# A change to a kernel

A Trainium2 kernel in raw Bass. Each change is traced through the code before it is run; then its result is given, and at the end why.

## The inputs

From the reference program:

~~~python
kernel_name = 'mk_lm_tower_d2_tok_ids4096_r4_b8214f'
~~~

The reference program's inputs, by name, type and shape:

~~~text
x: int32 [2, 1024]
L0_tok_dim_embedding: float32 [50257, 8]
L0_tok_compatibility: float32 [8, 8]
L0_attn_Wq: float32 [1024, 1024]
L0_attn_Wk: float32 [1024, 256]
L0_attn_Wv: float32 [1024, 256]
L0_attn_Wo: float32 [1024, 1024]
L0_ffn_W_base: float32 [1024, 1024]
L0_ffn_b_base: float32 [1024]
L0_ffn_W_router: float32 [8, 1024]
L0_ffn_A: float32 [8, 16, 1024]
L0_ffn_B: float32 [8, 1024, 16]
L1_attn_Wq: float32 [1024, 1024]
L1_attn_Wk: float32 [256, 1024]
L1_attn_Wv: float32 [256, 1024]
L1_attn_Wo: float32 [1024, 1024]
L1_ffn_A: float32 [8, 16, 1024]
L1_ffn_B: float32 [8, 1024, 16]
L1_ffn_Wr: float32 [8, 1024]
L1_ffn_br: float32 [8]
~~~

## The kernel

This version passes the check below. Parts that the changes do not touch are left out, as marked.

~~~python
from contextlib import ExitStack
from itertools import count
import concourse.bass as bass
from concourse import mybir
ALU = mybir.AluOpType
ACT = mybir.ActivationFunctionType
AX_X = mybir.AxisListType.X
F32 = mybir.dt.float32
BF16 = mybir.dt.bfloat16
I32 = mybir.dt.int32
U32 = mybir.dt.uint32
ds = bass.ds
P = 128
B = 2
T = 1024
D = 1024
NT = B * T // P
TT = T // P
KD = D // P
H = 32
# ... lines 21 to 24 left out
QK = (H + HKV) * DH
QKV = QK + HKV * DH
NQK = QK // P
SPLITS = 3
# ... lines 29 to 32 left out
NE = 8
R = 16
ER = NE * R
# ... lines 36 to 38 left out
KEEP = 128
AIM = KEEP - 3.5
# ... lines 41 to 43 left out
NS = 2 * (TT - 1)
PASSES = 5
# ... lines 46 to 55 left out
def inv_sqrt(nc, dve, x, x_half, tmp, y):
    nc.vector.tensor_scalar(y.bitcast(I32), x.bitcast(I32), -0.5, float(0x5F3759DF), ALU.mult, ALU.add)
    dve.drain()
    for _ in range(3):
        nc.vector.tensor_tensor(tmp, y, y, ALU.mult)
        dve.drain()
        nc.vector.tensor_tensor(tmp, tmp, x_half, ALU.mult)
        dve.drain()
        nc.vector.scalar_tensor_tensor(out=y, in0=tmp, scalar=1.5, in1=y, op0=ALU.add, op1=ALU.mult)
        dve.drain()
def layer_norm(nc, dve, x, stats, mv, rstd, out):
# ... lines 67 to 71 left out
    v, v_half, tmp, y = (rstd[:, k:k + 1] for k in range(4))
# ... lines 73 to 75 left out
    inv_sqrt(nc, dve, v, v_half, tmp, y)
    return nc.vector.tensor_scalar(out, x, mv[:, 0:1], y, ALU.subtract, ALU.mult)
def token_map(nc, ids, embedding, compat, const, h_dram):
    with ExitStack() as ctx:
        sb = lambda n, s, d=F32: ctx.enter_context(nc.sbuf_tensor(n, s, d))
        ps = lambda n, s: ctx.enter_context(nc.psum_tensor(n, s, F32))
        sem = lambda n: ctx.enter_context(nc.semaphore(n))
# ... lines 83 to 98 left out
        with nc.Block() as block:
            @block.gpsimd
            def _(pool):
# ... lines 102 to 109 left out
            def _(sp):
# ... lines 111 to 118 left out
            def _(dve):
# ... lines 120 to 122 left out
                nc.vector.tensor_tensor(prob[:, :, :], rows[:, :, :], top[:, :].unsqueeze(2).to_broadcast([P, NT, C]),
                                        ALU.subtract).then_inc(shifted, 1)
# ... lines 125 to 140 left out
            def _(pe):
# ... lines 142 to 161 left out
            def _(act):
# ... lines 163 to 170 left out
NUMBERS = count()
def wait_alone(eng, sem, value, met, met_value):
    if isinstance(value, int):
        eng.wait_ge(sem, value)
        return
    with eng.register(f"target_{next(NUMBERS)}") as target:
        eng.reg_mov(target, value)
        eng.wait_ge(met, met_value)
        eng.wait_ge(sem, target)
def project(nc, tag, w_in, use, w_dram, const, h_dram, qk_dram, v_dram):
    with ExitStack() as ctx:
        sb = lambda n, s, d=F32: ctx.enter_context(nc.sbuf_tensor(tag + n, s, d))
        ps = lambda n, s: ctx.enter_context(nc.psum_tensor(tag + n, s, F32))
        sem = lambda n: ctx.enter_context(nc.semaphore(tag + n))
# ... lines 185 to 193 left out
        part = sb("part", [P, 2, SPLITS * QK], BF16)
# ... lines 195 to 211 left out
        with nc.Block() as block:
            @block.sync
            def _(sp):
# ... lines 215 to 245 left out
            def _(pe):
                def row_transposes(j, par):
                    pe.wait_ge(hn_ready, j + 1)
                    if not (isinstance(j, int) and j == 0):
# ... lines 250 to 253 left out
                def qkv(j, par, n):
                    if n == 0:
                        pe.wait_ge(hT_ready, j + 1)
                    if not (isinstance(j, int) and j == 0):
# ... lines 258 to 260 left out
                    for k in range(KD):
                        if isinstance(j, int) and j == 0 and n == 0:
# ... lines 263 to 266 left out
                def qk_transposes(j, par):
                    pe.wait_ge(parts_ready, j + 1)
                    if not (isinstance(j, int) and j == 0):
                        pe.wait_ge(qkT_ready, j * NQ)
                    for t, (a, n) in enumerate(TURNS):
                        if t >= 3:
                            pe.wait_ge(qkT_ready, j * NQ + (t - 2))
                        for c in range(0, n, P):
                            m = nc.tensor.transpose(ps_qk[:, t % 3, c:c + P], part[:, par, a + c:a + c + P],
                                                    ident_b[:, :])
                        m.then_inc(qkT_done, 1)
                def step(j, par, first, last):
                    qkv(j, par, 0)
                    if not first:
# ... lines 281 to 291 left out
            def _(act):
                def row_evac(j, par):
                    act.wait_ge(hT_done, j + 1)
                    if not (isinstance(j, int) and j < 2):
# ... lines 296 to 303 left out
                def step(j, par, first, last):
                    if not first:
                        if not (isinstance(j, int) and j < 3):
# ... lines 307 to 323 left out
            def _(pool):
                def step(j, par, first, last):
                    x = rot[:, par, :]
                    hi, mid, lo = (part[:, par, k * QK:(k + 1) * QK] for k in range(SPLITS))
                    if not (isinstance(j, int) and j < 2):
# ... lines 329 to 332 left out
                    nc.gpsimd.tensor_tensor(x, x, hi, ALU.subtract)
# ... lines 334 to 336 left out
                    nc.gpsimd.tensor_tensor(lo, x, mid, ALU.subtract).then_inc(parts_ready, 1)
# ... lines 338 to 345 left out
            def _(dve):
                def norm(j, par):
                    if isinstance(j, int):
# ... lines 349 to 351 left out
                    if not (isinstance(j, int) and j < 2):
# ... lines 353 to 355 left out
                def rotate(j, par, n):
# ... lines 357 to 359 left out
                    if n == 0 and not (isinstance(j, int) and j < 2):
# ... lines 361 to 373 left out
                def step(j, par, first, last):
# ... lines 375 to 378 left out
                    if not (isinstance(j, int) and j < 2):
# ... lines 380 to 391 left out
def load_queries_keys(sp, gi, q, k, qk_dram, arrived, wait=None):
# ... lines 393 to 402 left out
def load_values(sp, gi, v, v_dram, arrived, wait=None):
# ... lines 404 to 413 left out
def attention(nc, const, qk_dram, v_dram, o_dram):
    GROUPS = B * HKV
    STEPS = 2 * G * TT
    CHUNKS = [c for i in range(TT) for c in [(i, a) for a, _ in chunks((i + 1) * P)]]
    NC = len(CHUNKS)
    with ExitStack() as ctx:
        sb = lambda n, s, d=F32: ctx.enter_context(nc.sbuf_tensor("a0_" + n, s, d))
        ps = lambda n, s: ctx.enter_context(nc.psum_tensor("a0_" + n, s, F32))
        sem = lambda n: ctx.enter_context(nc.semaphore("a0_" + n))
# ... lines 423 to 434 left out
        probT_act, probT_dve, pv_done, o_ready = sem("probT_act"), sem("probT_dve"), sem("pv_done"), sem("o_ready")
        o_out = [sem("o_out0"), sem("o_out1")]
        LOADED = 16 * 17
        def steps():
# ... lines 439 to 446 left out
        PLAN = list(steps())
        IC = 2 * G * NC
        with nc.Block() as block:
            @block.sync
            def _(sp):
# ... lines 452 to 456 left out
                def store(gi, x, it):
                    store_outputs(sp, gi, o[:, x, :, :], o_dram, o_out[x],
                                  lambda: wait_alone(sp, o_ready, it * 2 * G + (x + 1) * G, const_in, 32))
# ... lines 460 to 470 left out
            def _(pe):
                pe.wait_ge(const_ready, 1)
                with pe.Fori(0, GROUPS // 2) as it:
# ... lines 474 to 491 left out
                    def turn(s, unit, i, mine):
                        pe.wait_ge(exp_done, it * STEPS + (s + 1))
                        for n, a, w in mine:
                            if n >= 2:
                                evacuated(n - 2)
                            for c in range(0, w, P):
                                mm = nc.tensor.transpose(ps_t[:, n % 2, c:c + P], prob[:, s % 2, a + c:a + c + P],
                                                         ident[:, :])
                            mm.then_inc(t_done, 1)
                    def values(s, unit, i, mine):
                        if unit >= 2 and i == 0:
                            pe.wait_ge(o_ready, it * (2 * G) + (unit - 1))
                        for n, a, w in mine:
                            evacuated(n)
                        x = unit // G
                        for b in range(i + 1):
                            mm = nc.tensor.matmul(ps_o[:, unit % 2, i * DH:(i + 1) * DH], probT[:, s % 2, b * P:(b + 1) * P],
                                                  v[:, x, b * DH:(b + 1) * DH], start=(b == 0), stop=(b == i))
                        mm.then_inc(pv_done, 1)
                    scores(*PLAN[0])
                    scores(*PLAN[1])
                    for s in range(STEPS):
                        turn(*PLAN[s])
                        if s + 2 < STEPS:
                            scores(*PLAN[s + 2])
                        if s >= 1:
                            values(*PLAN[s - 1])
                    values(*PLAN[STEPS - 1])
            @block.scalar
            def _(act):
                with act.Fori(0, GROUPS // 2) as it:
                    def exps(s, unit, i, mine):
                        act.wait_ge(shift_ready, it * STEPS + (s + 1))
                        if s >= 2:
                            act.wait_ge(t_done, it * IC + PLAN[s - 2][3][-1][0] + 1)
                        w = (i + 1) * P
                        nc.scalar.activation(prob[:, s % 2, 0:w], ps_s[:, s % 2, 0:w], ACT.Exp, scale=SCALE,
                                             bias=shift[:, s % 16:s % 16 + 1],
                                             accum_out=total[:, unit % 2, i:i + 1]).then_inc(exp_done, 1)
# ... lines 531 to 537 left out
                    exps(*PLAN[0])
                    for s in range(STEPS):
                        if s + 1 < STEPS:
                            exps(*PLAN[s + 1])
                        evac(*PLAN[s])
            @block.vector
            def _(dve):
# ... lines 545 to 547 left out
                with dve.Fori(0, GROUPS // 2) as it:
# ... lines 549 to 563 left out
                    def normalise(unit):
                        x, m = unit // G, unit % G
                        dve.wait_ge(pv_done, it * STEPS + (unit + 1) * TT)
                        nc.vector.reciprocal(inv[:, unit % 2, :], total[:, unit % 2, :])
                        dve.drain()
                        nc.vector.tensor_tensor(o[:, x, :, m * DH:(m + 1) * DH], ps_o[:, unit % 2, 0:TT * DH].rearrange("p (i c) -> p i c", c=DH),
                                                inv[:, unit % 2, :].unsqueeze(2).to_broadcast([P, TT, DH]),
                                                ALU.mult).then_inc(o_ready, 1)
                    maxima(*PLAN[0])
                    for s in range(STEPS):
# ... lines 574 to 576 left out
                        if s % TT == 2 and s > TT:
                            normalise(s // TT - 1)
                    normalise(2 * G - 1)
def kept_attention(nc, const, qk_dram, v_dram, o_dram):
    PAIRS = B * H // 2
    PPG = G // 2
    TILES = [(m, i) for m in range(2) for i in range(TT)]
    RANKED = [(m, i) for m, i in TILES if i]
    CH = [(n, m, i, a, w) for n, (m, i, a, w) in enumerate(
        (m, i, a, w) for m, i in TILES for a, w in chunks((i + 1) * P))]
    NC = len(CH)
    with ExitStack() as ctx:
        sb = lambda n, s, d=F32: ctx.enter_context(nc.sbuf_tensor("a1_" + n, s, d))
        ps = lambda n, s: ctx.enter_context(nc.psum_tensor("a1_" + n, s, F32))
        sem = lambda n: ctx.enter_context(nc.semaphore("a1_" + n))
        ident, bias_f = sb("ident", [P, P]), sb("bias_f", [P, P])
        ident_b, bias_b = sb("ident_b", [P, P], BF16), sb("bias_b", [P, P], BF16)
        table = sb("table", [P, 4, NS])
        iota = sb("iota", [P, 8])
        q, k, v = sb("q", [P, 2, G, T], BF16), sb("k", [P, 2, T], BF16), sb("v", [P, TT * DH])
        x = sb("x", [P, 2, 2 * SEG])
        prob = sb("prob", [P, 2, 2 * SEG])
        probT = sb("probT", [P, 2, T])
        o = sb("o", [P, TT, G * DH])
        sign = sb("sign", [P, SEG], BF16)
        above = sb("above", [P, 2, T], BF16)
        below = sb("below", [P, 2, T])
        top, shift = sb("top", [P, 2, 2 * TT]), sb("shift", [P, 2, 2 * TT])
# ... lines 605 to 613 stand in the diff
        rank, nine = sb("rank", [P, NS]), sb("nine", [P, NS, 9])
        hot, pick = sb("hot", [P, NS, 8]), sb("pick", [P, NS, 8])
        limit, follow = sb("limit", [P, NS]), sb("follow", [P, NS])
        fail, failT = sb("fail", [P, 32]), sb("failT", [P, 32])
        fail2, fail2T, flag, any_flag = sb("fail2", [P, 32]), sb("fail2T", [P, 32]), sb("flag", [P, 32], I32), sb("any", [P, 1], I32)
        best, floor = sb("best", [P, 8]), sb("floor", [P, 1])
        ps_s, ps_t, ps_o = ps("ps_s", [P, 2, 2 * BANK]), ps("ps_t", [P, 3, BANK]), ps("ps_o", [P, 2 * TT, DH])
        const_in, const_ready = sem("const_in"), sem("const_ready")
        qk_in, v_in, o_out = sem("qk_in"), sem("v_in"), sem("o_out")
        s_done, x_ready = sem("s_done"), sem("x_ready")
        t_ready, signs_done = sem("t_ready"), sem("signs_done")
        exp_done, prob_ready = sem("exp_done"), sem("prob_ready")
        turn_done, probT_ready, pv_done, o_ready = sem("turn_done"), sem("probT_ready"), sem("pv_done"), sem("o_ready")
        def ps_seg(m, i):
            return m * SEG + off(i)
        def stages(s):
            return dict(score=s + 1 < PAIRS, search=0 <= s < PAIRS, keep=0 <= s - 1 < PAIRS, value=0 <= s - 2 < PAIRS)
        ALL = dict(score=True, search=True, keep=True, value=True)
        FIRST_LOOP, LOOPS = 4, (PAIRS - 6) // 2
        def over_slots(eng, slot):
# ... lines 634 to 638 left out
            for s in range(FIRST_LOOP + 2 * LOOPS, PAIRS + 2):
                slot(s, s % 2, stages(s))
        def share(seq, part, parts):
            return seq[len(seq) * part // parts:len(seq) * (part + 1) // parts]
        with nc.Block() as block:
            @block.sync
            def _(sp):
                sp.dma_start(ident[:, :], const["ident"]).then_inc(const_in, 16)
                sp.dma_start(bias_f[:, :], const["causal"]).then_inc(const_in, 16)
                sp.dma_start(table[:, :, :], const["search"].rearrange("p (a n) -> p a n", a=4)).then_inc(const_in, 16)
# ... lines 649 to 654 left out
                def group(g, ahead, more):
                    if ahead:
                        load_next(g + 1)
                    store_outputs(sp, g, o[:, :, :], o_dram, o_out,
                                  lambda: wait_alone(sp, o_ready, g * PPG + PPG, const_in, 64))
# ... lines 660 to 668 left out
            def _(pe):
                pe.wait_ge(const_ready, 1)
                def slot(s, par, st):
                    def scores(n):
                        m, i = TILES[n]
                        if n == 0 and (1 - par) == 0:
                            pe.wait_ge(qk_in, (s + 1) * 128 + 256)
                        if not (isinstance(s, int) and s < 0 and n < 2):
# ... lines 677 to 685 left out
                    def turn(n, m, i, a, w):
                        if not (isinstance(s, int) and s == 2 and n < 3):
                            pe.wait_ge(probT_ready, (s - 2) * NC + (n - 2))
                        for c in range(0, w, P):
                            at = ps_seg(m, i) + a + c
                            mm = nc.tensor.transpose(ps_t[:, n % 3, c:c + P], prob[:, par, at:at + P], ident[:, :])
                        mm.then_inc(turn_done, 1)
                    def values(n):
                        m, i = TILES[n]
                        last = [c for c in CH if c[1:3] == (m, i)][-1][0]
                        pe.wait_ge(probT_ready, (s - 2) * NC + (last + 1))
                        for b in range(i + 1):
# ... lines 698 to 731 stand in the diff
                        at, w = ps_seg(m, i), (i + 1) * P
                        if i:
                            ins = nc.scalar.activation(prob[:, y, at:at + w], x[:, y, at:at + w], ACT.Exp, scale=SCALE,
                                                       bias=shift[:, y, n:n + 1])
                        else:
                            ins = nc.scalar.activation(prob[:, y, at:at + w], x[:, y, at:at + w], ACT.Exp, scale=SCALE,
                                                       bias=shift[:, y, n:n + 1], accum_out=total[:, y, n:n + 1])
                        ins.then_inc(exp_done, 1)
                    def evac(n, m, i, a, w):
                        act.wait_ge(turn_done, (s - 2) * NC + (n + 1))
                        tile = TILES.index((m, i))
# ... lines 743 to 762 stand in the diff
                dve.wait_ge(const_in, 64)
                nc.vector.tensor_copy(ident_b[:, :], ident[:, :])
                nc.vector.tensor_copy(bias_b[:, :], bias_f[:, :]).then_inc(const_ready, 1)
                nc.vector.memset(state[:, :, :, :], AIM)
                nc.vector.memset(fail[:, :], 0.0)
                nc.vector.memset(fail2[:, :], 0.0)
                nc.vector.memset(floor[:, :], MASKED)
                dve.drain()
                quantile, per_count, keys, half_cols = (table[:, k_, :] for k_ in range(4))
                def slot(s, par, st):
                    y = 1 - par
                    t, count = state[:, par, 0, :], state[:, par, 2, :]
                    def start(z):
                        t0 = state[:, z, 0, :]
                        dve.drain()
                        for n, (m, i) in enumerate(RANKED):
                            at = ps_seg(m, i)
                            step = 1 if i == 1 else 2 if i < 4 else 4
                            nc.vector.bn_stats(stats[:, n, :], x[:, z, at:at + i * P:step])
                        nc.vector.tensor_scalar(shift[:, z, :], top[:, z, :], -SCALE, None, ALU.mult)
                        dve.drain()
                        for n in range(NS):
                            nc.vector.bn_aggr(mv[:, n, :], stats[:, n, :])
                        dve.drain()
                        nc.vector.tensor_scalar(var[:, :], mv[:, :, 1], 1e-20, None, ALU.add)
                        nc.vector.tensor_scalar(var_h[:, :], mv[:, :, 1], 1e-20, -0.5, ALU.add, ALU.mult)
                        dve.drain()
                        inv_sqrt(nc, dve, var[:, :], var_h[:, :], tmp[:, :], rs[:, :])
# ... lines 791 to 819 stand in the diff
                        nc.vector.tensor_scalar(open_[:, :], tmp[:, :], 3.6 ** 2, None, ALU.is_gt)
                        if p == 0:
                            nc.vector.scalar_tensor_tensor(out=new[:, :], in0=count, scalar=-AIM, in1=dev[:, :],
                                                           op0=ALU.add, op1=ALU.mult)
# ... lines 824 to 843 stand in the diff
                            ins.then_inc(t_ready, 1)
                    def rank_steps(n):
                        m, i = RANKED[n]
                        at, w, r = ps_seg(m, i), (i + 1) * P, n % 2
                        tl = state[:, y, 0, n:n + 1]
                        return (
                            lambda: nc.vector.tensor_scalar(above[:, r, 0:w], x[:, y, at:at + w], tl, None, ALU.is_ge,
                                                            ALU.add, accum_out=exact[:, n:n + 1]),
                            lambda: nc.vector.scalar_tensor_tensor(out=below[:, r, 0:w], in0=above[:, r, 0:w],
                                                                   scalar=MASKED, in1=x[:, y, at:at + w], op0=ALU.mult,
                                                                   op1=ALU.add),
                            lambda: nc.vector.max(nine[:, n, 1:9], below[:, r, 0:w]),
                        )
                    def rank_some(part, parts):
                        mine = share(list(range(NS)), part, parts)
                        todo = [rank_steps(n) for n in mine]
                        for c in range(len(mine) + 2):
                            for d in (2, 1, 0):
                                if 0 <= c - d < len(mine):
                                    todo[c - d][d]()
                            dve.drain()
                    def choose():
                        tl = state[:, y, 0, :]
                        nc.vector.tensor_scalar(rank[:, :], exact[:, :], -1.0, float(KEEP), ALU.mult, ALU.add)
                        nc.vector.tensor_copy(nine[:, :, 0], tl)
                        dve.drain()
                        nc.vector.tensor_tensor(hot[:, :, :], iota[:, :].unsqueeze(1).to_broadcast([P, NS, 8]),
                                                rank[:, :].unsqueeze(2).to_broadcast([P, NS, 8]), ALU.is_equal)
                        dve.drain()
                        nc.vector.tensor_tensor(pick[:, :, :], hot[:, :, :], nine[:, :, 0:8], ALU.mult)
                        dve.drain()
                        nc.vector.tensor_reduce(limit[:, :], pick[:, :, :], AX_X, ALU.add)
                        nc.vector.tensor_tensor(hot[:, :, :], hot[:, :, :], nine[:, :, 1:9], ALU.mult)
                        dve.drain()
                        nc.vector.tensor_reduce(follow[:, :], hot[:, :, :], AX_X, ALU.add)
                        dve.drain()
                        nc.vector.tensor_tensor(fail[:, 0:NS], follow[:, :], limit[:, :], ALU.is_ge)
                        dve.drain()
                        nc.vector.transpose(failT[:, :], fail[:, :])
                        dve.drain()
                        nc.vector.tensor_reduce(fail2[:, 0:1], failT[:, :], AX_X, ALU.max)
                        dve.drain()
                        nc.vector.transpose(fail2T[:, :], fail2[:, :])
                        dve.drain()
                        nc.vector.tensor_copy(flag[:, :], fail2T[:, :])
                        nc.vector.tensor_reduce(any_flag[:, :], fail2T[:, :], AX_X, ALU.max)
                        dve.drain()
# ... lines 891 to 897 left out
                    def select_exactly(n):
# ... lines 899 to 912 left out
                        nc.vector.copy_predicated(x[:, y, at:at + w], lost, floor[:, :].to_broadcast([P, w]))
                        dve.drain()
                    def keep(n):
                        m, i = TILES[n]
                        if i == 0:
                            return
                        r = RANKED.index((m, i))
                        at, w = ps_seg(m, i), (i + 1) * P
                        dve.wait_ge(exp_done, (s - 1) * (2 * TT) + (n + 1))
                        nc.vector.scalar_tensor_tensor(out=prob[:, y, at:at + w], in0=x[:, y, at:at + w],
                                                       scalar=limit[:, r:r + 1], in1=prob[:, y, at:at + w],
                                                       op0=ALU.is_ge, op1=ALU.mult,
                                                       accum_out=total[:, y, n:n + 1]).then_inc(prob_ready, 1)
                    def fetch(n):
                        m, i = TILES[n]
                        at, w = ps_seg(m, i), (i + 1) * P
# ... lines 929 to 936 stand in the diff
                                if st["keep"] and n == 1:
                                    dve.drain()
                                fetch(n - 1)
                            if st["keep"]:
                                dve.drain()
                    def normalise():
                        dve.wait_ge(pv_done, (s - 2) * (2 * TT) + 2 * TT)
                        nc.vector.reciprocal(inv[:, :], total[:, par, :])
                        dve.drain()
                        for m in range(2):
                            c = (2 * par + m) * DH
                            ins = nc.vector.tensor_tensor(
                                o[:, :, c:c + DH], ps_o[:, m * TT:(m + 1) * TT, :],
                                inv[:, m * TT:(m + 1) * TT].unsqueeze(2).to_broadcast([P, TT, DH]), ALU.mult)
                        ins.then_inc(o_ready, 1)
                    def exact_where_needed():
                        with dve.If_ne(raised(any_flag), 0):
                            wait_alone(dve, exp_done, (s - 1) * (2 * TT) + 2 * TT, const_in, 64)
                            for n in range(NS):
                                with dve.If_ne(raised(flag[:, n:n + 1]), 0):
                                    select_exactly(n)
# ... lines 958 to 986 stand in the diff
    top2 = base_dram is not None
    AR = ER + NE
    with ExitStack() as ctx:
        sb = lambda n, s, d=F32: ctx.enter_context(nc.sbuf_tensor(tag + n, s, d))
        ps = lambda n, s: ctx.enter_context(nc.psum_tensor(tag + n, s, F32))
        sem = lambda n: ctx.enter_context(nc.semaphore(tag + n))
        ident = sb("ident", [P, P])
        iota = sb("iota", [P, NE])
        wo = sb("wo", [P, KD, D])
        base = sb("base", [P, KD, D]) if top2 else None
        ar = sb("ar", [P, KD, AR])
        bT = sb("bT", [P, D])
        bias = sb("bias", [P, D if top2 else NE])
# ... lines 1000 to 1002 left out
        low, lowT = sb("low", [P, ER]), sb("lowT", [P, P])
# ... lines 1004 to 1008 left out
        part = sb("part", [P, 2])
# ... lines 1010 to 1019 left out
        with nc.Block() as block:
            @block.sync
            def _(sp):
# ... lines 1023 to 1029 left out
                sp.dma_start(bias[:, :], bias_dram.partition_broadcast(P)).then_inc(rest_in, 16)
# ... lines 1031 to 1052 left out
            def _(pe):
                def out_transposes(j, par):
                    pe.wait_ge(o_in[par], (j - par) * 8 + 16)
                    if not (isinstance(j, int) and j == 0):
# ... lines 1057 to 1060 left out
                def out_project(j, par):
                    pe.wait_ge(oT_ready, j + 1)
                    if not (isinstance(j, int) and j == 0):
                        pe.wait_ge(added, j)
                    for a, n in chunks(D):
                        for k in range(KD):
                            if isinstance(j, int) and j == 0 and a == 0:
# ... lines 1068 to 1077 left out
                def down(j, par):
                    pe.wait_ge(hT_ready, j + 1)
                    if not (isinstance(j, int) and j == 0):
# ... lines 1081 to 1085 left out
                def dense(j, par):
                    if not (isinstance(j, int) and j == 0):
# ... lines 1088 to 1092 left out
                def up(j, par):
                    pe.wait_ge(low_ready, j + 1)
                    nc.tensor.transpose(ps_l[:, 0:P], low[:, :], ident[:, :]).then_inc(lowT_done, 1)
                    if not top2 and not (isinstance(j, int) and j == 0):
# ... lines 1097 to 1102 left out
                def step(j, par, first, last):
# ... lines 1104 to 1107 left out
                    if top2:
                        if first:
# ... lines 1110 to 1121 left out
            def _(act):
# ... lines 1123 to 1127 left out
                def out_evac(j):
                    if not (isinstance(j, int) and j == 0):
                        act.wait_ge(wo_done, j)
                    evac(j, oT_done, oT, oT_ready)
                def row_evac(j):
                    if not (isinstance(j, int) and j == 0):
                        act.wait_ge(lowT_done, j)
                    evac(j, hT_done, hT, hT_ready)
                def step(j, par, first, last):
                    act.wait_ge(neg_ready, j + 1)
                    nc.scalar.activation(expd[:, :], logit[:, :], ACT.Exp, bias=neg[:, :],
                                         accum_out=total[:, :]).then_inc(exp_done, 1)
# ... lines 1140 to 1142 left out
                    if not first:
# ... lines 1144 to 1151 left out
            def _(dve):
                def residual(j, par):
# ... lines 1154 to 1157 left out
                    if not (isinstance(j, int) and j == 0):
                        dve.wait_ge(hT_done, j)
                    layer_norm(nc, dve, h[:, par, :], stats[:, :], mv[:, :], rstd[:, :], hn[:, :]).then_inc(hn_ready, 1)
                def route(j, par):
# ... lines 1162 to 1164 left out
                    else:
                        nc.vector.tensor_tensor(logit[:, :], ps_a[:, ER:AR], bias[:, 0:NE], ALU.add)
# ... lines 1167 to 1171 left out
                    if top2:
# ... lines 1173 to 1182 left out
                        nc.vector.tensor_scalar(part[:, :], best[:, 0:2], inv[:, :], LORA, ALU.mult, ALU.mult)
                        dve.drain()
                        nc.vector.tensor_scalar(one[:, :], iota[:, :], at_f[:, 0:1], part[:, 0:1], ALU.is_equal,
                                                ALU.mult)
                        nc.vector.tensor_scalar(mix[:, :], iota[:, :], at_f[:, 1:2], part[:, 1:2], ALU.is_equal,
# ... lines 1188 to 1195 left out
                    if not (isinstance(j, int) and j == 0):
                        dve.wait_ge(lowT_done, j)
                    nc.vector.tensor_tensor(low[:, :].rearrange("p (e r) -> p e r", r=R),
# ... lines 1199 to 1201 left out
                def finish(j, par):
                    if not (isinstance(j, int) and j < 2):
                        dve.wait_ge(y_out[par], (j - par) * 8)
                    if top2:
                        nc.vector.tensor_tensor(h[:, par, :], h[:, par, :], bias[:, :], ALU.add)
# ... lines 1207 to 1209 left out
                def step(j, par, first, last):
                    route(j, par)
                    if not last:
                        residual(j + 1, 1 - par)
                    finish(j, par)
                dve.wait_ge(rest_in, 16 * ab_loads)
                residual(0, 0)
                step(0, 0, True, False)
                step(1, 1, False, False)
                with dve.Fori(0, (NT - 4) // 2) as r:
                    for c in (2, 3):
                        step(r * 2 + c, c % 2, False, False)
                step(NT - 2, 0, False, False)
# ... lines 1223 to 1229 stand in the diff
    rope = np.concatenate([cos, cos, -sin, sin], axis=1).astype(np.float32)
    rope = rope.reshape(TT, P, 2 * DH).transpose(1, 0, 2).reshape(P, TT * 2 * DH)
    causal = np.where(np.arange(P)[None, :] > np.arange(P)[:, None], MASKED, 0.0).astype(np.float32)
    row = np.arange(P)[:, None]
# ... lines 1234 to 1241 stand in the diff
    iota = np.broadcast_to(np.arange(16, dtype=np.float32), (P, 16))
    return {"ident": np.eye(P, dtype=np.float32), "rope": np.ascontiguousarray(rope), "causal": causal,
            "search": np.ascontiguousarray(search), "iota": np.ascontiguousarray(iota)}
def build(nc, t, out, const, layers=9):
    dram = lambda n, s, d=F32: nc.dram_tensor(n, s, d, kind="Internal").ap()
    h0, h1 = dram("h0", (B * T, D)), dram("h1", (B * T, D))
    qk0, v0, o0 = dram("qk0", (SPLITS * QK, B * T), BF16), dram("v0", (P, HKV * NT * DH)), dram("o0", (B * T, D))
    qk1, v1, o1 = dram("qk1", (SPLITS * QK, B * T), BF16), dram("v1", (P, HKV * NT * DH)), dram("o1", (B * T, D))
    with ExitStack() as ctx:
        w_in = [ctx.enter_context(nc.semaphore(f"w_in{k}")) for k in range(KD)]
        token_map(nc, t["ids"], t["embedding"], t["compat"], const, h0)
# ... lines 1253 to 1261 left out
def dump(nc, h, out):
    with nc.sbuf_tensor("dump", [P, NT * D], F32) as x, nc.semaphore("dump_a") as a, nc.Block() as block:
        @block.sync
        def _(sp):
# ... lines 1266 to 1270 left out
def kernel(**inputs):
    import numpy as np
    import concourse.bacc as bacc
    from concourse.bass_utils import run_bass_kernel_spmd as run
    x = {k: np.asarray(v) for k, v in inputs.items()}
    arrays = {
# ... lines 1277 to 1279 left out
        "wqkv0": np.concatenate([x["L0_attn_Wq"], x["L0_attn_Wk"], x["L0_attn_Wv"]], axis=1),
        "wo0": x["L0_attn_Wo"],
        "ar0": np.concatenate([x["L0_ffn_A"].reshape(ER, D), x["L0_ffn_W_router"]], axis=0).T,
# ... lines 1283 to 1285 left out
        "wqkv1": np.concatenate([x["L1_attn_Wq"], x["L1_attn_Wk"], x["L1_attn_Wv"]], axis=0).T,
        "wo1": x["L1_attn_Wo"].T,
        "ar1": np.concatenate([x["L1_ffn_A"].reshape(ER, D), x["L1_ffn_Wr"]], axis=0).T,
# ... lines 1289 to 1294 left out
    for group, aps in ((arrays, taps), (consts, tabs)):
        for name, a in group.items():
            a = np.ascontiguousarray(a)
            feed[f"in_{name}"] = a
            aps[name] = nc.dram_tensor(f"in_{name}", a.shape, mybir.dt.from_np(a.dtype), kind="ExternalInput").ap()
# ... lines 1300 to 1303 left out
~~~

## The check

Each version is built for the chip and then run in the instruction-level simulator with its race detector on. The run must end, and the outputs must be finite and agree with the reference within bounds. A version can fail by a data race, a semaphore race, a deadlock, NaN or inf, wrong values, a read of memory that it has not written, or a refusal by the build. The simulator fills memory that was never written with NaN and refuses most reads of bytes that still belong to an earlier tile.

## Change 1, to the kernel above

~~~diff
--- before.py
+++ after.py
@@ -605,9 +605,9 @@
         total, inv = sb("total", [P, 2, 2 * TT]), sb("inv", [P, 2 * TT])
         stats, mv = sb("stats", [P, NS, 6]), sb("mv", [P, NS, 2])
         var, var_h, tmp, rs, dev = (sb(n, [P, NS]) for n in ("var", "var_h", "tmp", "rs", "dev"))
-        signs = sb("signs", [P, NS])
+        signs = sb("signs", [P, 2, NS])
         state = sb("state", [P, 2, 4, NS])
-        bracket = sb("bracket", [P, 2, 2, NS])
+        bracket = sb("bracket", [P, 2, 2, 2, NS])
         side = sb("side", [P, 2, NS], I32)
         span, new, open_ = sb("span", [P, 2, NS]), sb("new", [P, NS]), sb("open", [P, NS], I32)
         exact = sb("exact", [P, NS])
@@ -698,34 +698,41 @@
                             mm = nc.tensor.matmul(ps_o[:, n, :], probT[:, n % 2, b * P:(b + 1) * P],
                                                   v[:, b * DH:(b + 1) * DH], start=(b == 0), stop=(b == i))
                         mm.then_inc(pv_done, 1)
+                    def head_values(m):
+                        first = m * TT
+                        for n in range(first, first + TT):
+                            for c in CH:
+                                if c[1:3] == TILES[n]:
+                                    turn(*c)
+                            if n > first:
+                                values(n - 1)
+                        values(first + TT - 1)
                     if st["value"]:
                         if par == 0:
                             pe.wait_ge(v_in, (s - 2) * 8 + 16)
                         pe.wait_ge(prob_ready, (s - 2) * NS + NS)
                         if not (isinstance(s, int) and s == 2):
                             pe.wait_ge(o_ready, s - 2)
-                        for n in range(2 * TT):
-                            for c in CH:
-                                if c[1:3] == TILES[n]:
-                                    turn(*c)
-                            if n:
-                                values(n - 1)
-                        values(2 * TT - 1)
+                        head_values(0)
                     if st["score"]:
                         for n in range(2 * TT):
                             scores(n)
+                    if st["value"]:
+                        head_values(1)
                 over_slots(pe, slot)
             @block.scalar
             def _(act):
                 def slot(s, par, st):
                     def count(p):
+                        if p == 0:
+                            act.drain()
                         act.wait_ge(t_ready, s * PASSES + (p + 1))
                         for n, (m, i) in enumerate(RANKED):
                             at, w = ps_seg(m, i), (i + 1) * P
                             if n == TT - 1:
                                 act.drain()
                             ins = nc.scalar.activation(sign[:, off(i):off(i) + w], x[:, par, at:at + w], ACT.Sign, scale=-1.0,
-                                                       bias=state[:, par, 0, n:n + 1], accum_out=signs[:, n:n + 1])
+                                                       bias=state[:, par, 0, n:n + 1], accum_out=signs[:, par, n:n + 1])
                         ins.then_inc(signs_done, 1)
                     def exps(n, y):
                         m, i = TILES[n]
@@ -743,20 +750,21 @@
                         if tile >= 2 or not (isinstance(s, int) and s == 2):
                             act.wait_ge(pv_done, (s - 2) * (2 * TT) + (tile - 1))
                         nc.scalar.copy(probT[:, tile % 2, a:a + w], ps_t[:, n % 3, 0:w]).then_inc(probT_ready, 1)
-                    EARLY = 3
+                    EXPS = [range(0, TT), range(TT, TT + 4), range(TT + 4, 2 * TT), (), ()]
+                    EVACS = [(), (0,), (), (1,), ()]
+                    if st["keep"] and not st["search"]:
+                        act.wait_ge(t_ready, PAIRS * PASSES)
+                        act.wait_ge(o_ready, s - 2)
                     for p in range(PASSES):
                         if st["search"]:
                             count(p)
-                        if p < EARLY:
-                            if st["keep"]:
-                                if p == 0 and not st["search"]:
-                                    act.wait_ge(t_ready, PAIRS * PASSES)
-                                    act.wait_ge(o_ready, s - 2)
-                                for n in share(list(range(2 * TT)), p, EARLY):
-                                    exps(n, 1 - par)
-                            if st["value"]:
-                                for c in share(CH, p, EARLY):
+                        if st["value"]:
+                            for c in CH:
+                                if c[1] in EVACS[p]:
                                     evac(*c)
+                        if st["keep"]:
+                            for n in EXPS[p]:
+                                exps(n, 1 - par)
                 over_slots(act, slot)
             @block.vector
             def _(dve):
@@ -791,29 +799,29 @@
                         nc.vector.tensor_tensor(dev[:, :], var[:, :], rs[:, :], ALU.mult)
                         dve.drain()
                         nc.vector.tensor_tensor(tmp[:, :], dev[:, :], quantile, ALU.mult)
-                        nc.vector.scalar_tensor_tensor(out=bracket[:, 0, 0, :], in0=dev[:, :], scalar=-2.5,
+                        nc.vector.scalar_tensor_tensor(out=bracket[:, z, 0, 0, :], in0=dev[:, :], scalar=-2.5,
                                                        in1=mv[:, :, 0], op0=ALU.mult, op1=ALU.add)
-                        nc.vector.tensor_copy(bracket[:, 0, 1, :], keys)
+                        nc.vector.tensor_copy(bracket[:, z, 0, 1, :], keys)
                         for m in range(2):
-                            nc.vector.tensor_copy(bracket[:, 1, 0, m * (TT - 1):(m + 1) * (TT - 1)],
+                            nc.vector.tensor_copy(bracket[:, z, 1, 0, m * (TT - 1):(m + 1) * (TT - 1)],
                                                   top[:, z, m * TT + 1:(m + 1) * TT])
-                        nc.vector.memset(bracket[:, 1, 1, :], 0.0)
+                        nc.vector.memset(bracket[:, z, 1, 1, :], 0.0)
                         dve.drain()
                         nc.vector.tensor_tensor(tmp[:, :], tmp[:, :], mv[:, :, 0], ALU.add)
                         nc.vector.tensor_tensor(dev[:, :], dev[:, :], per_count, ALU.mult)
                         dve.drain()
-                        nc.vector.tensor_tensor(t0, tmp[:, :], bracket[:, 1, 0, :], ALU.min).then_inc(t_ready, 1)
+                        nc.vector.tensor_tensor(t0, tmp[:, :], bracket[:, z, 1, 0, :], ALU.min).then_inc(t_ready, 1)
                     def narrow(p):
                         dve.wait_ge(signs_done, s * PASSES + (p + 1))
-                        nc.vector.scalar_tensor_tensor(out=count, in0=signs[:, :], scalar=-0.5, in1=half_cols,
+                        nc.vector.scalar_tensor_tensor(out=count, in0=signs[:, par, :], scalar=-0.5, in1=half_cols,
                                                        op0=ALU.mult, op1=ALU.add)
                         dve.drain()
                         nc.vector.tensor_tensor(side[:, :, :], state[:, par, 2:4, :], state[:, par, 1:3, :], ALU.is_gt)
                         nc.vector.tensor_scalar(tmp[:, :], count, AIM, None, ALU.subtract)
                         dve.drain()
-                        nc.vector.copy_predicated(bracket[:, :, 0, :], side[:, :, :],
+                        nc.vector.copy_predicated(bracket[:, par, :, 0, :], side[:, :, :],
                                                   t.unsqueeze(1).to_broadcast([P, 2, NS]))
-                        nc.vector.copy_predicated(bracket[:, :, 1, :], side[:, :, :],
+                        nc.vector.copy_predicated(bracket[:, par, :, 1, :], side[:, :, :],
                                                   count.unsqueeze(1).to_broadcast([P, 2, NS]))
                         nc.vector.tensor_tensor(tmp[:, :], tmp[:, :], tmp[:, :], ALU.mult)
                         dve.drain()
@@ -824,20 +832,20 @@
                             dve.drain()
                             nc.vector.tensor_tensor(new[:, :], new[:, :], t, ALU.add)
                             dve.drain()
-                            nc.vector.tensor_tensor(new[:, :], new[:, :], bracket[:, 1, 0, :], ALU.min)
+                            nc.vector.tensor_tensor(new[:, :], new[:, :], bracket[:, par, 1, 0, :], ALU.min)
                             dve.drain()
-                            nc.vector.tensor_tensor(new[:, :], new[:, :], bracket[:, 0, 0, :], ALU.max)
+                            nc.vector.tensor_tensor(new[:, :], new[:, :], bracket[:, par, 0, 0, :], ALU.max)
                         else:
-                            nc.vector.tensor_tensor(span[:, :, :], bracket[:, 0, :, :], bracket[:, 1, :, :],
+                            nc.vector.tensor_tensor(span[:, :, :], bracket[:, par, 0, :, :], bracket[:, par, 1, :, :],
                                                     ALU.subtract)
                             dve.drain()
                             nc.vector.reciprocal(rs[:, :], span[:, 1, :])
-                            nc.vector.scalar_tensor_tensor(out=new[:, :], in0=bracket[:, 0, 1, :], scalar=-AIM,
+                            nc.vector.scalar_tensor_tensor(out=new[:, :], in0=bracket[:, par, 0, 1, :], scalar=-AIM,
                                                            in1=span[:, 0, :], op0=ALU.add, op1=ALU.mult)
                             dve.drain()
                             nc.vector.tensor_tensor(new[:, :], new[:, :], rs[:, :], ALU.mult)
                             dve.drain()
-                            nc.vector.tensor_tensor(new[:, :], bracket[:, 0, 0, :], new[:, :], ALU.subtract)
+                            nc.vector.tensor_tensor(new[:, :], bracket[:, par, 0, 0, :], new[:, :], ALU.subtract)
                         dve.drain()
                         ins = nc.vector.copy_predicated(t, open_[:, :], new[:, :])
                         if p < PASSES - 1:
@@ -929,8 +937,8 @@
                         dve.wait_ge(s_done, (s + 1) * (2 * TT) + (n + 1))
                         nc.vector.tensor_scalar(x[:, y, at:at + w], ps_s[:, n % 2, 0:w], 1.0, None, ALU.mult, ALU.max,
                                                 accum_out=top[:, y, n:n + 1]).then_inc(x_ready, 1)
-                    def keep_and_fetch(part, parts):
-                        for n in share(list(range(2 * TT + 1)), part, parts):
+                    def keep_and_fetch(steps):
+                        for n in steps:
                             if st["keep"] and n < 2 * TT:
                                 keep(n)
                             if st["score"] and n >= 1:
@@ -958,29 +966,28 @@
                                 dve.nop()
                         dve.nop()
                         dve.drain()
-                    RANK, REST = 3, PASSES - 3
-                    if st["search"]:
-                        for p in range(PASSES):
-                            if st["keep"] and p < RANK:
-                                rank_some(p, RANK)
-                                if p == RANK - 1:
-                                    choose()
-                                    exact_where_needed()
-                            if p >= RANK:
-                                keep_and_fetch(p - RANK, REST)
+                    def part(p):
+                        if st["keep"]:
+                            if p < 2:
+                                rank_some(p, 2)
+                            if p == 2:
+                                choose()
+                                exact_where_needed()
+                        if p == 2:
+                            keep_and_fetch(range(0, TT - 1))
+                        if p == 3:
+                            keep_and_fetch(range(TT - 1, 2 * TT + 1))
+                        if p == 4:
+                            if st["score"]:
+                                start(y)
+                            if st["value"]:
+                                normalise()
+                            dve.drain()
+                    for p in range(PASSES):
+                        part(p)
+                        if st["search"]:
                             narrow(p)
                             dve.drain()
-                    else:
-                        if st["keep"]:
-                            rank_some(0, 1)
-                            choose()
-                            exact_where_needed()
-                        keep_and_fetch(0, 1)
-                    if st["value"]:
-                        normalise()
-                    if st["score"]:
-                        start(y)
-                        dve.drain()
                 flags = (dve.alloc_register("flag_sum"), dve.alloc_register("flag_one"))
                 over_slots(dve, slot)
 def mixture(nc, tag, w_in, use, wo_dram, ar_dram, b_dram, base_dram, bias_dram, const, h_dram, o_dram, out_dram):
@@ -1223,7 +1230,7 @@
                 step(NT - 1, 1, False, True)
 def constants():
     import numpy as np
-    from statistics import NormalDist
+    from math import erf, sqrt
     inv_freq = (np.float32(1.0) / np.float32(10000.0) ** (np.arange(HALF, dtype=np.float32) / np.float32(HALF)))
     ang = np.arange(T, dtype=np.float32)[:, None] * inv_freq[None, :].astype(np.float32)
     cos, sin = np.cos(ang), np.sin(ang)
@@ -1234,8 +1241,11 @@
     tile = np.tile(np.arange(1, TT), 2)[None, :]
     keys = tile * P + row + 1
     share = np.clip(1 - AIM / keys, 0.02, 0.98)
-    nd = NormalDist()
-    z = np.vectorize(nd.inv_cdf)(share)
+    low, high = np.full(share.shape, -4.0), np.full(share.shape, 4.0)
+    for _ in range(40):
+        z = (low + high) / 2
+        under = np.vectorize(lambda a: (1 + erf(a / sqrt(2))) / 2)(z) < share
+        low, high = np.where(under, z, low), np.where(under, high, z)
     slope = keys * np.exp(-z * z / 2) / np.sqrt(2 * np.pi)
     half = (tile + 1) * (P / 2) + 0.0 * row
     search = np.stack([z, 1 / slope, keys, half], axis=1).reshape(P, 4 * NS).astype(np.float32)
~~~

### Trace

1. Hunks in diff order.
   - Buffers: `signs` becomes [P,2,NS] and `bracket` becomes [P,2,2,2,NS].
   - PE slot: `head_values(0)`, then all `scores`, then `head_values(1)`. This touches ps_t, ps_s, ps_o, probT, `turn_done`, `pv_done` and `probT_ready`.
   - ACT `count`: `act.drain()` at p==0, and the accumulator goes to `signs[:, par, n]`.
   - ACT slot: `EXPS`/`EVACS` replace `share`; the `t_ready`/`o_ready` pair for keep without search moves ahead of the pass loop.
   - DVE `start`/`narrow`: `bracket[:, z]` or `bracket[:, par]`, and `signs[:, par]`.
   - DVE `keep_and_fetch(steps)`, and `part(p)` before `narrow(p)`. `start(y)` and `normalise()` move into p==4, with `start` first.
   - `constants`: `z` by 40 bisections with `erf`.

2. Sizes and operands. NS = 14, so `signs` grows by 56 bytes and `bracket` by 224 bytes per partition, which is small. `bracket[:, par, :, 0, :]` is [P,2,14], the shape of `side`; `par` is used as a Python index. All four planes of `bracket[:, z]` are written by `start` before `narrow(0)` reads them. This closes.

3. Constants. Shares are clipped to 0.02..0.98, so |z| stays below 2.1 inside the interval [-4, 4]. Forty halvings reach far below float32 precision. The meaning is unchanged.

4. Is there a deadlock? Take slot s in the middle.
   - ACT `count(0)` needs `t_ready` 5s+1, from `start` in slot s-1. `exps` 0..7 follow.
   - DVE runs `rank_some(0,2)`, and `narrow(0)` raises 5s+2. ACT `count(1)` passes and evacuates head 0 against PE's `head_values(0)`.
   - PE's `o_ready` s-2 is raised by `normalise` in slot s-1. Then PE scores.
   - `narrow(1)` raises 5s+3, and ACT finishes the exps at p=1 and p=2. DVE part 2 needs `exp_done` up to 2·TT at most, all issued by p=2 behind waits already met. Its fetches need `s_done`, and PE can supply that after head 0.
   - `narrow(2)` raises 5s+4, and ACT p=3 evacuates head 1. Part 3 fetches the rest, so PE reaches `head_values(1)`.
   - Part 4's `normalise` needs `pv_done` (s-2)·16+16, which head 1 supplies.
   - `narrow(4)` needs signs 5s+5, from `count(4)`, which waits on `narrow(3)`.
   No cycle is seen.

5. Do the `t_ready` counts still match? `start` of unit 0 gives 1; narrows 0..3 give 2..5; the next `start` gives 6. `narrow(4)` raises nothing, since the increment stands under `if p < PASSES - 1`. For slot PAIRS the target PAIRS·5 is reached at the last `narrow(3)`. The values hold.

6. `start(y)` now precedes `narrow(4)`, so what do they share?
   - `signs`: `count(0)` of slot s+1 may run beside `narrow(4)` of slot s, on the other parity. Closed by the new dimension.
   - `bracket`: the same, closed by z.
   - `dev`: `start` leaves it for `narrow(0)`; `narrow(4)` takes the else branch and does not touch it.
   - `tmp`, `rs`: scratch, separated by the `dve.drain()` ending part 4.
   - `sign`: `count(0)` of the next slot may follow `count(4)` with no DVE round trip. The added `act.drain()` orders them.

7. `x` and `prob`. `fetch(n-1)` overwrites `x[:, y]` of a tile that ACT's `exps` reads. `keep(1)` waits for exp 2 before `fetch(0)`; `keep(9)` waits for exp 10 before `fetch(8)`; `keep(15)` waits for exp 16 before `fetch(15)`. The two step ranges join to 0..16. `prob[:, y]`, rewritten by `exps` in slot s, was read by PE's transposes in slot s-1, and ACT itself waited for all their `turn_done` in that slot's evacuations. These close.

8. `shift[:, y]` is written by `start(y)` in p==4, after `keep(15)` has waited for all 16 exps of the unit that reads it. This closes.

9. `total`: who reads the half that `exps` writes? For i == 0, `exps` has `accum_out=total[:, y, n:n + 1]` with y = 1 - par. `normalise` reads `nc.vector.reciprocal(inv[:, :], total[:, par, :])`.
   - Slot 2 (par 0, value unit 0): DVE reads total[:, 0, 0:16].
   - Slot 3 (par 1, keep unit 2): ACT `exps(0, 0)` writes total[:, 0, 0].
   The same float lies under both. What makes ACT in slot 3 come after DVE's reciprocal in slot 2?

10. ACT's waits in slot 3 before `exps(0, 0)`: the block with `act.wait_ge(o_ready, s - 2)` is under `st["keep"] and not st["search"]`, and slot 3 searches, so it is skipped. `count(0)` waits for `t_ready` 3·5+1 = 16. `exps` itself has no wait. So value 16 is the only new cross-engine edge.

11. Who raises 16? It is the last line of `start(y)` in slot 2. Before the change `normalise()` came ahead of `start(y)`, with the drain inside `start` between them, so 16 implied that the reciprocal had read `total`. Now p == 4 runs `start(y)` and afterwards `normalise()`. Value 16 is raised before the reciprocal is issued, and `normalise` may still be held at `dve.wait_ge(pv_done, ...)`.

12. Can another path order them? `o_ready` from slot 2 is consumed by PE at the top of slot 3 and reaches ACT through `turn_done` only at p=1, after `exps(0)`. `narrow(0)` of slot 3, which raises 17, is also consumed only by `count(1)`. `act.drain()` concerns ACT's own instructions. ACT's slot-2 waits on `turn_done` and `pv_done` (up to tile-1) order it after PE, not after DVE's read. The Trainium skill's overview says that engines run in parallel and synchronise only through semaphores, so nothing orders this read and write.

13. The other i == 0 tile, n = 8, is written at p=1 after `count(1)` saw 17, which follows the drained `normalise` on DVE. Only column 0 is exposed, in each slot from 3 on that both searches and keeps. The keep-only slot, s = PAIRS, has the explicit `o_ready` wait.

14. Weighing. Counts, deadlock, scratch sharing and the doubled buffers hold. `total[:, y, 0]` is left with an unordered ACT write against a DVE read, first at slot 3, because the increment that used to cover `normalise` now precedes it. The fourteen Sign activations of `count(0)` probably delay the write long enough for the values to come out right, so a wrong number is less likely than a report by the race detector. The left-out lines of `over_slots` could hold an engine barrier only for later slots, if at all. The forecast is a data race on `total`.

Verdict before the run: it fails with a data race (chance of passing: 12 in 100).

### Result

The version failed with a data race.

~~~text
RaceCondition: Single-core race (core 0)
WRITE(a1_total) without proper synchronization with prior op READ(a1_total) which is DVE instruction #3601, but this WRITE is only synchronized with DVE instructions through #3600.
Prior Instruction I-12244 : DVE Reciprocal wait:S[a1_pv_done]>=16 out=[dt.float32@a1_inv_set:[[16, 128], [1, 16]]] in=[dt.float32@a1_total_set:[[32, 128], [1, 16]]] 
Current Instruction I-9204 : ACT Activation out=[dt.float32@a1_prob_set:[[18432, 128], [1, 128]], dt.float32@a1_total_set:[[32, 128], [1, 1]]] in=[dt.float32@a1_x_set:[[18432, 128], [1, 128]], dt.float32@a1_shift_set:[[32, 128], [1, 1]], 0.1767766952966369, 0] func=ActivationFunctionType.Exp  update:S[a1_exp_done]++1
~~~

## Trying a fix

Steps 9 to 12 found this fault. ACT I-9204, the Exp of tile 0 writing one column of a1_total, reaches DVE only through #3600, while I-12244, the Reciprocal in `normalise`, is #3601. ACT must wait for the previous slot's `o_ready` before tile 0's Exp; waiting there leaves `start(y)` ahead of `normalise()` and `count(0)` free to run.

~~~diff
--- before.py
+++ after.py
@@ -764,4 +764,6 @@
                                     evac(*c)
                         if st["keep"]:
+                            if p == 0 and st["search"] and st["value"] and not (isinstance(s, int) and s == 2):
+                                act.wait_ge(o_ready, s - 2)
                             for n in EXPS[p]:
                                 exps(n, 1 - par)
~~~

Slot s-1 raises `o_ready` to s-2 behind the drained reciprocal, so from slot 3 the write of `total` follows the read. Slots 1 and 2 have no earlier `normalise` and skip the wait. A cycle is unlikely: that `normalise` needs only `pv_done` of slot s-1, whose evacuations ACT has already issued. The remaining risk is a second fault hidden behind this one, such as a load in a left-out line that relied on the old PE order. Chance of passing: 85 in 100.

The patched version passed the check.

The run confirms that the wait closes the race and that no second fault shows; it did not run on a chip. The patch cures the fault. "ACT must wait" is too strong: `normalise()` ahead of `start(y)` would order the pair too, at the cost of the change's new order. The patch gives up the overlap of the p == 0 exps with the previous `normalise`; tiles 1 to 7 wait too, though they write no `total`.

## Why change 1 failed

The rule is the one in the Trainium skill's overview: engines run in parallel, and unsynchronised access to one memory is a real hazard. In the original kernel `normalise()` preceded `start(y)`, whose leading `dve.drain()` stood between them, so the `t_ready` increment covered the read. A chip could overwrite the sum before it is read (not run).

The trace in hindsight. The forecast was right. Step 11 decided it: value 16 "is raised before the reciprocal is issued". Steps 9 to 13 hold, and their counts come out the same when recomputed, including 16 and 17 for `t_ready` and column 0 as the only exposed one. The failing run bears out step 12, that nothing orders the pair. Step 14's remark that the Sign activations probably delay the write long enough is a guess (not run), and its aside on `over_slots` rested on left-out lines. No second fault was named, and the patched version showed none.

To carry over. When two calls on one engine are swapped and the first now ends with a semaphore increment that another engine waits on, list every read and write in the call moved behind it. For each read, check that every later write of those bytes by another engine is still ordered after it by some wait; for each write, check the same of every later read or write; and in PSUM check it of every later access, read or write, by another engine to the same bank and quadrant.
